# A change to a kernel

A Trainium2 kernel in raw Bass for eight cores. Each change is traced through the code before it is run; then its result is given, and at the end why.

## The kernel

This version passes the check below.

~~~python
import itertools
from contextlib import ExitStack
import concourse.bass as bass
from concourse import mybir
ALU = mybir.AluOpType
ACT = mybir.ActivationFunctionType
AX = mybir.AxisListType
F32 = mybir.dt.float32
P = 128
LAYERS = 2
RANK = 2
CORES = 8
TB = 128
SB = 2
MATS = TB
BATCHES = TB // MATS
PIECES = 1
SIDE = 128
PAIRS = SIDE // SB
GROUP = 8
GROUPS = SIDE // GROUP
GROUP_PAIRS = GROUP // SB
STEP = 32
STEP_GROUPS = STEP // GROUP
STEP_PAIRS = STEP // SB
ROUNDS = SIDE // STEP
SLOTS = 3
RINGS = 2
K_SLOTS = 8
FIRSTS = RANK + 1
DEPTHS = {"dve": 3, "pool": 3}
WARMUPS = 20
PARTS = 2
EXTRA = 8
AHEAD = 5
LENT = 57
PHASES = (("k", 0), ("q", 0), ("q", 1), ("k", 1))
def build(nc, x, base, q_factors, k_factors, out):
    STRIPS, HALVES = x.shape[:2]
    M = base.shape[2]
    FACTORS = FIRSTS + RANK * M
    E = P // M
    BLOCKS = STRIPS // PAIRS
    PIECE = SIDE // E
    PIECE_PAIRS = PIECE // SB
    TILES = [(h, bl) for h in range(HALVES) for bl in range(BLOCKS)]
    STEPS = [(tile, p, r) for tile in range(len(TILES)) for p in range(len(PHASES)) for r in range(ROUNDS)]
    K_STEPS = [step for step, (_, p, _) in enumerate(STEPS) if PHASES[p][0] == "k"]
    assert x.shape[2] == 1 and TB == SIDE and STEP == 2 * PIECE
    early, late = range(PIECE), range(PIECE, STEP)
    items = {
        "dve": [("piece", (layer, bl)) for layer, bl in ((0, 0), (1, 0), (0, 1), (1, 1))],
        "pool": [("rows", (h, layer, r, those)) for h in range(HALVES) for layer in range(LAYERS)
                 for r in range(ROUNDS) for those in (early, late)],
    }
    SENT_STEPS = 2
    X_AT = (0, PAIRS + EXTRA)
    Y_AT = (PAIRS, EXTRA)
    AHEAD_CHUNKS = EXTRA // GROUP_PAIRS
    def falling(tile, p):
        return PHASES[p][0] == "k" and (tile + (p > 0)) % 2 == 1 and (tile, p) != (len(TILES) - 1, len(PHASES) - 1)
    def chunk(tile, p, b):
        return GROUPS - 1 - b if falling(tile, p) else b
    def in_order(step, slots):
        if falling(*STEPS[step][:2]):
            return range(STEP_GROUPS - slots.stop, STEP_GROUPS - slots.start)
        return slots
    def chunks_of(step):
        if step == 0:
            return [("dve", range(slot, slot + 1)) for slot in range(STEP_GROUPS)]
        tile, p, _ = STEPS[step - 1]
        if p % 2 == 0:
            return [("dve", in_order(step, slots)) for slots in (range(0, 2), range(2, 4))]
        chunks = [("act", range(0, 2)), ("pool", range(2, 3)), ("dve", range(3, 4))]
        if tile < BLOCKS:
            chunks = [("act", range(0, 3)), ("dve", range(3, 4))]
        return [(b, in_order(step, slots)) for b, slots in chunks]
    with ExitStack() as ctx:
        def sb(name, shape):
            return ctx.enter_context(nc.sbuf_tensor(name, shape, F32))
        def sem(name):
            return ctx.enter_context(nc.semaphore(name))
        region = sb("tile", [P, 2 * PAIRS + EXTRA, SIDE, SB])
        ring = sb("ring", [P, RINGS, STEP, M, E])
        q_table = sb("q_table", [P, LAYERS, ROUNDS, STEP, M])
        k_table = sb("k_table", [P, K_SLOTS, STEP, M])
        same_e = sb("same_e", [P, E])
        same_m = sb("same_m", [P, M])
        same_m_of_piece = sb("same_m_of_piece", [P, M])
        base_sb = sb("base_sb", [P, LAYERS, M])
        pool_factors = sb("pool_factors", [P, DEPTHS["pool"], PIECE, FACTORS])
        pool_diag = sb("pool_diag", [P, PIECE, M])
        def lend(first, *sizes):
            room = region[:, first:, :, :].rearrange("p a t w -> p (a t w)")
            ends = list(itertools.accumulate(sizes))
            return [room[:, end - size:end] for size, end in zip(sizes, ends)]
        columns = nc.dram_tensor("columns", [LAYERS, BLOCKS, E, M, PIECE * M], F32).ap()
        prod = ctx.enter_context(nc.psum_tensor("prod", [P, SLOTS, GROUP, P], F32))
        mask = ctx.enter_context(nc.psum_tensor("mask", [P, E], F32))
        idle = ctx.enter_context(nc.psum_tensor("idle", [P, PIECE * M], F32))
        to_all, first_factors, ident, warm = lend(PAIRS + LENT, E * P, PIECE * FACTORS, P, 1)
        *late_factors, dve_diag, pieces = lend(2 * PAIRS, *[PIECE * FACTORS] * 2, PIECE * M, 2 * PIECE * M)
        diags = {"dve": dve_diag.rearrange("p (r n) -> p r n", n=M), "pool": pool_diag}
        pieces = pieces.rearrange("p (i r n) -> p i r n", i=2, n=M)
        factors = {"dve": [f.rearrange("p (r f) -> p r f", f=FACTORS) for f in (first_factors, *late_factors)],
                   "pool": [pool_factors[:, i, :, :] for i in range(DEPTHS["pool"])]}
        def factors_of(b, i):
            return 1 if b == "dve" and i == DEPTHS[b] else i % DEPTHS[b]
        third = prod[:, SLOTS - 1, :, :].rearrange("p j t -> p (j t)")
        half_table, bank = PIECE * M, GROUP * P // 2
        sent_to = [idle[:, :half_table], third[:, :half_table],
                   third[:, bank:bank + half_table], third[:, bank + half_table:bank + 2 * half_table]]
        base_loaded = sem("base_loaded")
        x_loaded = [sem(f"x_loaded{c}") for c in range(GROUPS)]
        stored = [sem(f"stored{c}") for c in range(GROUPS)]
        factors_loaded = {b: [sem(f"{b}_factors_loaded{i}") for i in range(DEPTHS[b])] for b in items}
        ident_zero = sem("ident_zero")
        ident_ready = sem("ident_ready")
        masks_ready = sem("masks_ready")
        base_ready = sem("base_ready")
        warmed = sem("warmed")
        to_all_ready = sem("to_all_ready")
        sent = sem("sent")
        sent_copied = sem("sent_copied")
        multiplied_out = {b: sem(f"{b}_multiplied_out") for b in items}
        summed = {b: sem(f"{b}_summed") for b in items}
        built = {b: sem(f"{b}_built") for b in items}
        saved = [sem(f"saved{i}") for i in range(LAYERS * BLOCKS)]
        k_loaded = [sem(f"k_loaded{i}") for i in range(K_SLOTS)]
        filled = {b: [sem(f"{b}_filled{i}") for i in range(RINGS)] for b in ("dve", "act", "pool")}
        multiplied = sem("multiplied")
        act_evac = sem("act_evac")
        dve_evac = sem("dve_evac")
        part_multiplied = sem("part_multiplied")
        part_added = sem("part_added")
        def group(tile, p, b):
            return (tile * len(PHASES) + p) * GROUPS + b
        def evacuated(tile, p, b):
            return (act_evac, dve_evac)[p % 2], (tile * 2 + p // 2) * GROUPS + b + 1
        def filled_by(step, slot):
            b = next(b for b, slots in chunks_of(step) if slot in slots)
            before = sum(o == b for s in range(step % RINGS, step, RINGS) for o, _ in chunks_of(s))
            those = [slots for o, slots in chunks_of(step) if o == b]
            return filled[b][step % RINGS], before + next(i for i, slots in enumerate(those) if slot in slots) + 1
        def wait_spread(eng, step):
            for _, slots in chunks_of(step):
                eng.wait_ge(*filled_by(step, slots[0]))
        def built_by(b, kind, what):
            return built[b], items[b].index((kind, what)) + 1
        def k_slot(step):
            return K_STEPS.index(step) % K_SLOTS
        def k_loads(step):
            return K_STEPS.index(step) // K_SLOTS + (k_slot(step) >= SENT_STEPS)
        def table_of(step):
            tile, p, r = STEPS[step]
            kind, layer = PHASES[p]
            return k_table[:, k_slot(step), :, :] if kind == "k" else q_table[:, layer, r, :, :]
        def factor_dmas(b, i):
            return E if items[b][i][0] == "piece" else 1
        def factors_there(b, i):
            those = [o for o in range(i + 1) if factors_of(b, o) == factors_of(b, i)]
            return factors_loaded[b][factors_of(b, i)], sum(factor_dmas(b, o) for o in those) * 16
        def make(eng, b, i):
            kind, what = items[b][i]
            count = PIECE
            sums = i * (2 if kind == "rows" else 1)
            diag, factor = diags[b][:, :, :], factors[b][factors_of(b, i)]
            first = factor[:, :, :RANK].rearrange("p r (f o) -> p r f o", o=1).broadcast_to([P, count, RANK, M])
            of_diag = factor[:, :, RANK:FIRSTS].broadcast_to([P, count, M])
            second = factor[:, :, FIRSTS:].rearrange("p r (f n) -> p r f n", f=RANK)
            same = same_m_of_piece if kind == "piece" else same_m
            if kind == "piece":
                entries = pieces[:, i % 2, :, :]
            else:
                h, layer, r, those = what
                entries = q_table[:, layer, r, those.start:those.stop, :]
            eng.wait_ge(*factors_there(b, i))
            if i:
                eng.wait_ge(built[b], i)
            eng.tensor_tensor(diag, same[:, :].rearrange("p (o n) -> p o n", o=1).broadcast_to([P, count, M]),
                              of_diag, ALU.mult).then_inc(multiplied_out[b], 1)
            eng.tensor_tensor(second, second, first, ALU.mult).then_inc(multiplied_out[b], 1)
            if kind == "piece" and i >= 2:
                eng.wait_ge(saved[i - 2], 16)
                eng.wait_ge(sent, SENT_STEPS * 2)
            if kind == "rows":
                eng.wait_ge(base_ready, 1)
                eng.wait_ge(multiplied_out[b], i * 2 + 1)
                eng.tensor_tensor(diag, diag, base_sb[:, layer, :].rearrange("p (o n) -> p o n", o=1).broadcast_to(
                    [P, count, M]), ALU.add).then_inc(summed[b], 1)
                sums += 1
                if h:
                    wait_spread(eng, STEPS.index((h * BLOCKS - 1, PHASES.index(("q", layer)), r)))
            eng.wait_ge(multiplied_out[b], i * 2 + 2)
            eng.tensor_tensor(entries, second[:, :, 0, :], second[:, :, 1, :], ALU.add).then_inc(summed[b], 1)
            eng.wait_ge(summed[b], sums + 1)
            eng.tensor_tensor(entries, entries, diag, ALU.add).then_inc(built[b], 1)
        def ready_to_spread(eng, step, slots):
            tile, p, r = STEPS[step]
            if step >= RINGS:
                before = STEPS[step - RINGS]
                last = in_order(step - RINGS, slots)[-1]
                eng.wait_ge(multiplied, group(*before[:2], before[2] * STEP_GROUPS + last) + 1)
            if step == 0:
                eng.wait_ge(sent, slots[-1] * GROUP // PIECE + 1)
            elif step < SENT_STEPS:
                eng.wait_ge(sent_copied, step)
            elif PHASES[p][0] == "k":
                eng.wait_ge(k_loaded[k_slot(step)], k_loads(step) * 32)
            else:
                those = early if slots[-1] * GROUP < late.start else late
                eng.wait_ge(*built_by("pool", "rows", (TILES[tile][0], PHASES[p][1], r, those)))
        def matrices(slots):
            return slice(slots.start * GROUP, slots.stop * GROUP)
        def spread_e(step, slots, e):
            return ring[:, step % RINGS, matrices(slots), :, e], table_of(step)[:, matrices(slots), :]
        def spread_all(step, slots, of_e):
            shape, those = [P, len(slots) * GROUP, M, E], matrices(slots)
            table = table_of(step)[:, those, :]
            if step == 0:
                half = those.start // PIECE
                table = sent_to[half].rearrange("p (r n) -> p r n", n=M)[:, those.start - half * PIECE:
                                                                        those.stop - half * PIECE, :]
            return (ring[:, step % RINGS, those, :, :],
                    table.rearrange("p j (n o) -> p j n o", o=1).broadcast_to(shape),
                    of_e[:, :].rearrange("p (a b e) -> p a b e", a=1, b=1).broadcast_to(shape), ALU.mult)
        def tile_of(tile, p, b):
            kind, layer = PHASES[p]
            first = (Y_AT, X_AT)[layer][tile % 2]
            if kind == "k":
                first += chunk(tile, p, b) * GROUP_PAIRS
                return region[:, first:first + GROUP_PAIRS, :, :]
            return region[:, first:first + PAIRS, b * GROUP:(b + 1) * GROUP, :]
        def products(tile, p, b):
            v = prod[:, group(tile, p, b) % SLOTS, :, :]
            if PHASES[p][0] == "k":
                return v.rearrange("p (a w) t -> p a t w", w=SB)
            return v.rearrange("p t (a w) -> p a t w", w=SB)
        part_pairs = GROUP_PAIRS // PARTS
        def in_parts(tile, p, b):
            return group(tile, p, b) >= group(len(TILES), 0, 0) - SLOTS
        def parts_of(b):
            first = (b - (GROUPS - SLOTS)) * PARTS + 1
            return [(first + i, slice(i * part_pairs, (i + 1) * part_pairs)) for i in range(PARTS)]
        block = ctx.enter_context(nc.Block())
        def load_factors(eng, b, i, shares=range(E)):
            kind, what = items[b][i]
            before = [o for o in range(i) if factors_of(b, o) == factors_of(b, i)]
            if before:
                eng.wait_ge(built[b], before[-1] + 1)
            there, loaded = factors[b][factors_of(b, i)], factors_loaded[b][factors_of(b, i)]
            if kind == "rows":
                h, layer, r, those = what
                first = r * STEP + those.start
                eng.dma_start(there.rearrange("p r f -> p (r f)"),
                              q_factors[layer, h, 0][:, first * FACTORS:(first + PIECE) * FACTORS]
                              ).then_inc(loaded, 16)
            else:
                layer, bl = what
                for share in shares:
                    first = bl * PAIRS + share * PIECE_PAIRS
                    some = k_factors[layer, first:first + PIECE_PAIRS, 0, :, :].rearrange("a (m e) f -> e m a f", e=E)
                    eng.dma_start(there[share * M:(share + 1) * M, :, :].rearrange("p (a w) f -> p a (w f)", w=SB),
                                  some[0]).then_inc(loaded, 16)
        @block.sync
        def _(sp):
            def strips(of, tile, those):
                h, bl = TILES[tile]
                first = bl * PAIRS
                return of[first + those.start:first + those.stop, h, 0, :, :, :].rearrange("a p t w -> p a t w")
            def load_x(tile, b):
                c = chunk(tile, 0, b)
                those = slice(c * GROUP_PAIRS, (c + 1) * GROUP_PAIRS)
                first = X_AT[tile % 2] + those.start
                sp.dma_start(region[:, first:first + GROUP_PAIRS, :, :], strips(x, tile, those)
                             ).then_inc(x_loaded[b], 16)
            def store(tile, b):
                first = chunk(tile, 3, b) * GROUP_PAIRS
                if not in_parts(tile, 3, b):
                    sp.wait_ge(*evacuated(tile, 3, b))
                    sp.dma_start(strips(out, tile, slice(first, first + GROUP_PAIRS)), tile_of(tile, 3, b)
                                 ).then_inc(stored[b], 16)
                    return
                for n, part in parts_of(b):
                    sp.wait_ge(part_added, n)
                    sp.dma_start(strips(out, tile, slice(first + part.start, first + part.stop)),
                                 tile_of(tile, 3, b)[:, part, :, :]).then_inc(stored[b], 16)
            def save(n):
                layer, bl = items["dve"][n][1]
                sp.wait_ge(built["dve"], n + 1)
                sp.dma_start(columns[layer, bl].rearrange("e m f -> (e m) f"),
                             pieces[:, n % 2, :, :].rearrange("p r n -> p (r n)")).then_inc(saved[n], 16)
            def load_columns(i):
                step = K_STEPS[i]
                tile, p, r = STEPS[step]
                what = PHASES[p][1], TILES[tile][1]
                if i >= K_SLOTS:
                    wait_spread(sp, K_STEPS[i - K_SLOTS])
                sp.wait_ge(saved[items["dve"].index(("piece", what))], 16)
                for half in range(STEP // PIECE):
                    some = columns[what[0], what[1], (ROUNDS - 1 - r if falling(tile, p) else r) * (STEP // PIECE) + half]
                    sp.dma_start(k_table[:, i % K_SLOTS, half * PIECE:(half + 1) * PIECE, :].rearrange("p r n -> p (r n)"),
                                 some.rearrange("m (o f) -> m o f", o=1).broadcast_to([M, E, PIECE * M])
                                 ).then_inc(k_loaded[i % K_SLOTS], 16)
            def load_first_x(c):
                if c >= AHEAD:
                    sp.wait_ge(x_loaded[c - AHEAD], 16)
                load_x(0, c)
            load_factors(sp, "dve", 0, range(E // 2))
            for c in range(3):
                load_first_x(c)
            load_factors(sp, "pool", 0)
            sp.dma_start(base_sb[:, :, :], base.rearrange("l p n -> p l n")).then_inc(base_loaded, 16)
            save(0)
            load_first_x(3)
            load_first_x(4)
            load_columns(2)
            load_first_x(5)
            load_columns(3)
            load_factors(sp, "pool", 1)
            for c in range(6, GROUPS):
                load_first_x(c)
                if c in (9, 12):
                    load_factors(sp, "pool", c // 3 - 1)
            for i in range(4, 7):
                load_factors(sp, "pool", i)
            load_factors(sp, "dve", 1)
            load_factors(sp, "dve", 2)
            for i in range(7, 2 * LAYERS * ROUNDS):
                load_factors(sp, "pool", i)
            save(1)
            for i in range(K_SLOTS // 2, K_SLOTS):
                load_columns(i)
            load_factors(sp, "dve", 3)
            save(2)
            save(3)
            for step, (tile, p, r) in enumerate(STEPS):
                if p in (1, 2):
                    i = (2 * tile + p) * ROUNDS + r
                    if K_SLOTS <= i < len(K_STEPS):
                        load_columns(i)
                if p in (1, 2) and tile % BLOCKS == BLOCKS - 1 and tile + 1 < len(TILES):
                    for half in range(2):
                        load_factors(sp, "pool", ((TILES[tile + 1][0] * LAYERS + p - 1) * ROUNDS + r) * 2 + half)
                if p == 2 and r == ROUNDS - 1 and tile + 1 < len(TILES):
                    for b in range(AHEAD_CHUNKS):
                        if tile:
                            sp.wait_ge(stored[GROUPS - 1 - b], tile * 16)
                        load_x(tile + 1, b)
                if p == 3:
                    for b in range(r * STEP_GROUPS, (r + 1) * STEP_GROUPS):
                        if tile + 1 < len(TILES) and b + AHEAD_CHUNKS < GROUPS:
                            sp.wait_ge(multiplied, group(tile, p, b) + 1)
                            load_x(tile + 1, b + AHEAD_CHUNKS)
                        store(tile, b)
            for c in range(GROUPS):
                sp.wait_ge(stored[c], (len(TILES) + (PARTS - 1) * in_parts(len(TILES) - 1, 3, c)) * 16)
        @block.gpsimd
        def _(pool):
            pool.memset(ident[:, :], 0.0).then_inc(ident_zero, 1)
            pool.wait_ge(ident_zero, 1)
            pool.affine_select(out=ident[:, :], in_=ident[:, :], compare_op=ALU.not_equal, fill=1.0,
                               base=0, pattern=[[-1, P]], channel_multiplier=1).then_inc(ident_ready, 1)
            pool.wait_ge(masks_ready, 4)
            for i in range(len(items["pool"])):
                make(pool, "pool", i)
            for step in range(1, len(STEPS)):
                for b, slots in chunks_of(step):
                    if b == "pool":
                        ready_to_spread(pool, step, slots)
                        pool.tensor_tensor(*spread_all(step, slots, same_e)).then_inc(filled["pool"][step % RINGS], 1)
        @block.vector
        def _(dve):
            def spread(step):
                for b, slots in chunks_of(step):
                    if b == "dve":
                        ready_to_spread(dve, step, slots)
                        dve.tensor_tensor(*spread_all(step, slots, mask if step else same_e)).then_inc(filled["dve"][step % RINGS], 1)
            def evacuate(tile, p, b):
                there = tile_of(tile, p, b)
                if in_parts(tile, p, b):
                    for n, part in parts_of(b):
                        dve.wait_ge(part_multiplied, n)
                        dve.tensor_tensor(there[:, part, :, :], products(tile, p, b)[:, part, :, :],
                                          there[:, part, :, :], ALU.add).then_inc(part_added, 1)
                    return
                dve.wait_ge(multiplied, group(tile, p, b) + 1)
                dve.tensor_tensor(there, products(tile, p, b), there, ALU.add).then_inc(dve_evac, 1)
            dve.wait_ge(ident_ready, 1)
            dve.tensor_reduce(same_m[:, :], ident[:, :].rearrange("p (m e) -> p m e", e=E), AX.X, ALU.add
                              ).then_inc(masks_ready, 1)
            dve.tensor_reduce(same_e[:, :], ident[:, :].rearrange("p (m e) -> p e m", e=E), AX.X, ALU.add
                              ).then_inc(masks_ready, 1)
            dve.tensor_reduce(mask[:, :], ident[:, :].rearrange("p (m e) -> p e m", e=E), AX.X, ALU.add
                              ).then_inc(masks_ready, 1)
            dve.tensor_reduce(same_m_of_piece[:, :], ident[:, :].rearrange("p (e m) -> p m e", e=E), AX.X, ALU.add
                              ).then_inc(masks_ready, 1)
            dve.wait_ge(masks_ready, 4)
            dve.tensor_copy(to_all.rearrange("p (s e) -> p s e", e=E),
                            ident[:, :].rearrange("p (s o) -> p s o", o=1).broadcast_to([P, P, E])
                            ).then_inc(to_all_ready, 1)
            make(dve, "dve", 0)
            spread(0)
            dve.wait_ge(base_loaded, 16)
            dve.tensor_tensor(base_sb[:, :, :], base_sb[:, :, :],
                              same_m[:, :].rearrange("p (o n) -> p o n", o=1).broadcast_to([P, LAYERS, M]),
                              ALU.add).then_inc(base_ready, 1)
            for step, (tile, p, r) in enumerate(STEPS):
                if p % 2 == 0:
                    spread(step + 1)
                    if (tile, p) == (0, 2) and r < LAYERS * BLOCKS - 1:
                        make(dve, "dve", r + 1)
                    continue
                if r == 0:
                    dve.wait_ge(*evacuated(tile, p - 1, GROUPS - 1))
                for s in range(STEP_GROUPS):
                    evacuate(tile, p, r * STEP_GROUPS + s)
                    if s == 1 and step + 1 < len(STEPS):
                        spread(step + 1)
        @block.scalar
        def _(act):
            def spread(step):
                for b, slots in chunks_of(step):
                    if b == "act":
                        ready_to_spread(act, step, slots)
                        for e in range(E):
                            dst, src = spread_e(step, slots, e)
                            last = act.activation(dst, src, ACT.Copy, scale=same_e[:, e:e + 1])
                        last.then_inc(filled["act"][step % RINGS], 1)
            def evacuate(tile, p, b):
                if p == 0 and tile and b >= AHEAD_CHUNKS:
                    act.wait_ge(stored[b - AHEAD_CHUNKS], tile * 16)
                if group(tile, p, b) == LENT // GROUP_PAIRS:
                    act.wait_ge(built["dve"], 1)
                    act.wait_ge(sent, SENT_STEPS * 2)
                act.wait_ge(multiplied, group(tile, p, b) + 1)
                act.activation(tile_of(tile, p, b), products(tile, p, b), ACT.Copy).then_inc(act_evac, 1)
            load_factors(act, "dve", 0, range(E // 2, E))
            act.wait_ge(masks_ready, 4)
            act.activation(warm[:, :], same_e[:, :1], ACT.Copy).then_inc(warmed, 1)
            act.wait_ge(warmed, 1)
            act.wait_ge(sent, SENT_STEPS * 2)
            act.activation(k_table[:, 1, :, :].rearrange("p r n -> p (r n)"), third[:, bank:bank + 2 * half_table], ACT.Copy
                           ).then_inc(sent_copied, 1)
            for step, (tile, p, r) in enumerate(STEPS):
                if p % 2 == 0:
                    for s in range(STEP_GROUPS):
                        evacuate(tile, p, r * STEP_GROUPS + s)
                elif step + 1 < len(STEPS):
                    spread(step + 1)
        @block.tensor
        def _(pe):
            pe.wait_ge(ident_ready, 1)
            for j in range(WARMUPS):
                pe.matmul(idle[:, :P], ident[:, :], ident[:, :], start=True, stop=True)
            def send(step):
                if step == 0:
                    pe.wait_ge(to_all_ready, 1)
                    pe.wait_ge(*built_by("dve", "piece", (0, 0)))
                for half in range(2):
                    share = step * 2 + half
                    pe.matmul(sent_to[share], to_all[:, share * P:(share + 1) * P],
                              pieces[:, 0, :, :].rearrange("p r n -> p (r n)"),
                              start=True, stop=True).then_inc(sent, 1)
            send(0)
            for step, (tile, p, r) in enumerate(STEPS):
                kind, layer = PHASES[p]
                first = (X_AT, Y_AT)[layer][tile % 2]
                src = region[:, first:first + PAIRS, :, :]
                for s in range(STEP_GROUPS):
                    b = r * STEP_GROUPS + s
                    g = group(tile, p, b)
                    slot = in_order(step, range(s, s + 1))[0]
                    if s in [in_order(step, slots)[0] for _, slots in chunks_of(step)]:
                        pe.wait_ge(*filled_by(step, slot))
                    if g >= SLOTS:
                        pe.wait_ge(*evacuated(*divmod((g - SLOTS) // GROUPS, len(PHASES)), (g - SLOTS) % GROUPS))
                    if p == 0:
                        pe.wait_ge(x_loaded[b], tile * 16 + 16)
                    if p == 2:
                        pe.wait_ge(*evacuated(tile, 1, b))
                    if g == 1:
                        send(1)
                    if g == SLOTS - 1:
                        pe.wait_ge(*filled_by(0, STEP_GROUPS - 1))
                        pe.wait_ge(sent_copied, 1)
                    for j in range(GROUP):
                        at = chunk(tile, p, b) * GROUP + j
                        cols = src[:, at // SB, :, at % SB] if kind == "k" else src[:, :, at, :]
                        last = pe.matmul(prod[:, g % SLOTS, j, :], ring[:, step % RINGS, slot * GROUP + j, :, :].rearrange(
                            "p n e -> p (n e)"), cols, start=True, stop=True)
                        if in_parts(tile, p, b) and (j + 1) % (part_pairs * SB) == 0:
                            last.then_inc(part_multiplied, 1)
                    if not in_parts(tile, p, b):
                        last.then_inc(multiplied, 1)
def kernel(**inputs):
    import numpy as np
    import concourse.bacc as bacc
    from concourse.bass_utils import run_bass_kernel_spmd
    _, M, T, S = inputs["x"].shape
    E = P // M
    HALVES = T // E // TB
    STRIPS = S // CORES // SB
    arrays = [{} for _ in range(CORES)]
    nc = bacc.Bacc("TRN2", target_bir_lowering=False, num_devices=1)
    def dram(name, every):
        for core, a in enumerate(every):
            arrays[core][name] = a
        return nc.dram_tensor(name, every[0].shape, F32, kind="ExternalInput").ap()
    def layers(part):
        return np.stack([np.asarray(inputs[f"L{l}_conv_{part}"]) for l in range(LAYERS)]).squeeze()
    def own(a):
        return [np.ascontiguousarray(c) for c in a]
    xs = np.asarray(inputs["x"]).reshape(M, E, HALVES, BATCHES, MATS, CORES, STRIPS, SB)
    x = dram("x_tiles", own(xs.transpose(5, 6, 2, 3, 0, 1, 4, 7).reshape(CORES, STRIPS, HALVES, BATCHES, P, MATS, SB)))
    base = dram("base", [np.repeat(layers("w"), E, axis=1)] * CORES)
    def factors(kind):
        first = np.concatenate([layers(kind + "w1"), layers(kind + "dd")[:, :, None]], axis=2)
        second = layers(kind + "w2")
        first = first.transpose(3, 0, 1, 2)
        second = np.broadcast_to(second.reshape(1, *second.shape[:2], RANK * M), (*first.shape[:3], RANK * M))
        return np.concatenate([first, second], axis=3)
    q = factors("q").reshape(M, LAYERS, E, HALVES, PIECES, -1).transpose(1, 3, 4, 0, 2, 5)
    q_factors = dram("q_factors", [np.ascontiguousarray(q).reshape(LAYERS, HALVES, PIECES, P, -1)] * CORES)
    k = factors("k").reshape(M, LAYERS, CORES, STRIPS, PIECES, -1).transpose(2, 1, 3, 4, 0, 5)
    k_factors = dram("k_factors", own(np.repeat(k, E, axis=4)))
    out = nc.dram_tensor("out_tiles", x.shape, F32, kind="ExternalOutput").ap()
    build(nc, x, base, q_factors, k_factors, out)
    r = run_bass_kernel_spmd(nc, arrays, core_ids=list(range(CORES)))
    ys = np.stack([r.results[c]["out_tiles"] for c in range(CORES)])
    ys = ys.reshape(CORES, STRIPS, HALVES, BATCHES, M, E, MATS, SB).transpose(4, 5, 2, 3, 6, 0, 1, 7)
    return np.ascontiguousarray(ys).reshape(1, M, T, S)
~~~

## The check

Each version is built for the chip and then run in the instruction-level simulator with its race detector on. The run must end, and the outputs must be finite and agree with the reference within bounds. A version can fail by a data race, a semaphore race, a deadlock, NaN or inf, wrong values, a read of memory that it has not written, or a refusal by the build. The simulator fills memory that was never written with NaN and refuses most reads of bytes that still belong to an earlier tile.

## Change 1, to the kernel above

~~~diff
--- before.py
+++ after.py
@@ -6,7 +6,9 @@
 ACT = mybir.ActivationFunctionType
 AX = mybir.AxisListType
 F32 = mybir.dt.float32
-P = 128
+P = 64
+FULL = 128
+SIDES = FULL // P
 LAYERS = 2
 RANK = 2
 CORES = 8
@@ -20,6 +22,8 @@
 GROUP = 8
 GROUPS = SIDE // GROUP
 GROUP_PAIRS = GROUP // SB
+GROUP_ROWS = GROUP // SIDES
+HALF = SIDE // SIDES
 STEP = 32
 STEP_GROUPS = STEP // GROUP
 STEP_PAIRS = STEP // SB
@@ -30,27 +34,28 @@
 FIRSTS = RANK + 1
 DEPTHS = {"dve": 3, "pool": 3}
 WARMUPS = 20
-PARTS = 2
-EXTRA = 8
+PARTS = 1
+EXTRA = 24
 AHEAD = 5
-LENT = 57
 PHASES = (("k", 0), ("q", 0), ("q", 1), ("k", 1))
 def build(nc, x, base, q_factors, k_factors, out):
     STRIPS, HALVES = x.shape[:2]
     M = base.shape[2]
     FACTORS = FIRSTS + RANK * M
     E = P // M
+    ALL_E = SIDES * E
     BLOCKS = STRIPS // PAIRS
-    PIECE = SIDE // E
+    BANDS = HALVES // SIDES
+    PIECE = SIDE // ALL_E
     PIECE_PAIRS = PIECE // SB
-    TILES = [(h, bl) for h in range(HALVES) for bl in range(BLOCKS)]
+    TILES = [(h, bl) for h in range(BANDS) for bl in range(BLOCKS)]
     STEPS = [(tile, p, r) for tile in range(len(TILES)) for p in range(len(PHASES)) for r in range(ROUNDS)]
     K_STEPS = [step for step, (_, p, _) in enumerate(STEPS) if PHASES[p][0] == "k"]
     assert x.shape[2] == 1 and TB == SIDE and STEP == 2 * PIECE
     early, late = range(PIECE), range(PIECE, STEP)
     items = {
         "dve": [("piece", (layer, bl)) for layer, bl in ((0, 0), (1, 0), (0, 1), (1, 1))],
-        "pool": [("rows", (h, layer, r, those)) for h in range(HALVES) for layer in range(LAYERS)
+        "pool": [("rows", (h, layer, r, those)) for h in range(BANDS) for layer in range(LAYERS)
                  for r in range(ROUNDS) for those in (early, late)],
     }
     SENT_STEPS = 2
@@ -80,34 +85,32 @@
             return ctx.enter_context(nc.sbuf_tensor(name, shape, F32))
         def sem(name):
             return ctx.enter_context(nc.semaphore(name))
-        region = sb("tile", [P, 2 * PAIRS + EXTRA, SIDE, SB])
-        ring = sb("ring", [P, RINGS, STEP, M, E])
-        q_table = sb("q_table", [P, LAYERS, ROUNDS, STEP, M])
-        k_table = sb("k_table", [P, K_SLOTS, STEP, M])
-        same_e = sb("same_e", [P, E])
-        same_m = sb("same_m", [P, M])
-        same_m_of_piece = sb("same_m_of_piece", [P, M])
-        base_sb = sb("base_sb", [P, LAYERS, M])
-        pool_factors = sb("pool_factors", [P, DEPTHS["pool"], PIECE, FACTORS])
-        pool_diag = sb("pool_diag", [P, PIECE, M])
-        def lend(first, *sizes):
-            room = region[:, first:, :, :].rearrange("p a t w -> p (a t w)")
-            ends = list(itertools.accumulate(sizes))
-            return [room[:, end - size:end] for size, end in zip(sizes, ends)]
-        columns = nc.dram_tensor("columns", [LAYERS, BLOCKS, E, M, PIECE * M], F32).ap()
-        prod = ctx.enter_context(nc.psum_tensor("prod", [P, SLOTS, GROUP, P], F32))
-        mask = ctx.enter_context(nc.psum_tensor("mask", [P, E], F32))
-        idle = ctx.enter_context(nc.psum_tensor("idle", [P, PIECE * M], F32))
-        to_all, first_factors, ident, warm = lend(PAIRS + LENT, E * P, PIECE * FACTORS, P, 1)
-        *late_factors, dve_diag, pieces = lend(2 * PAIRS, *[PIECE * FACTORS] * 2, PIECE * M, 2 * PIECE * M)
+        region = sb("tile", [FULL, 2 * PAIRS + EXTRA, SIDE, SB])
+        ring = sb("ring", [FULL, RINGS, STEP, M, E])
+        q_table = sb("q_table", [FULL, LAYERS, ROUNDS, STEP, M])
+        k_table = sb("k_table", [FULL, K_SLOTS, STEP, M])
+        same_e = sb("same_e", [FULL, E])
+        same_m = sb("same_m", [FULL, M])
+        same_m_of_piece = sb("same_m_of_piece", [FULL, M])
+        base_sb = sb("base_sb", [FULL, LAYERS, M])
+        pool_factors = sb("pool_factors", [FULL, DEPTHS["pool"], PIECE, FACTORS])
+        pool_diag = sb("pool_diag", [FULL, PIECE, M])
+        columns = nc.dram_tensor("columns", [LAYERS, BLOCKS, M, ALL_E, PIECE * M], F32).ap()
+        prod = ctx.enter_context(nc.psum_tensor("prod", [FULL, SLOTS, SIDES, GROUP * SIDE // SIDES], F32))
+        mask = ctx.enter_context(nc.psum_tensor("mask", [FULL, E], F32))
+        idle = ctx.enter_context(nc.psum_tensor("idle", [FULL, PIECE * M], F32))
+        room = region[:, 2 * PAIRS:, :, :].rearrange("p a t w -> p (a t w)")
+        sizes = [SENT_STEPS * 2 * FULL, FULL, 1, PIECE * M, 2 * PIECE * M] + [PIECE * FACTORS] * DEPTHS["dve"]
+        ends = list(itertools.accumulate(sizes))
+        to_all, ident, warm, dve_diag, pieces, *dve_factors = [room[:, end - size:end] for size, end in zip(sizes, ends)]
         diags = {"dve": dve_diag.rearrange("p (r n) -> p r n", n=M), "pool": pool_diag}
         pieces = pieces.rearrange("p (i r n) -> p i r n", i=2, n=M)
-        factors = {"dve": [f.rearrange("p (r f) -> p r f", f=FACTORS) for f in (first_factors, *late_factors)],
+        factors = {"dve": [f.rearrange("p (r f) -> p r f", f=FACTORS) for f in dve_factors],
                    "pool": [pool_factors[:, i, :, :] for i in range(DEPTHS["pool"])]}
         def factors_of(b, i):
             return 1 if b == "dve" and i == DEPTHS[b] else i % DEPTHS[b]
-        third = prod[:, SLOTS - 1, :, :].rearrange("p j t -> p (j t)")
-        half_table, bank = PIECE * M, GROUP * P // 2
+        third = prod[:, SLOTS - 1, :, :].rearrange("p a f -> p (a f)")
+        half_table, bank = PIECE * M, GROUP * SIDE // 2
         sent_to = [idle[:, :half_table], third[:, :half_table],
                    third[:, bank:bank + half_table], third[:, bank + half_table:bank + 2 * half_table]]
         base_loaded = sem("base_loaded")
@@ -156,7 +159,8 @@
             kind, layer = PHASES[p]
             return k_table[:, k_slot(step), :, :] if kind == "k" else q_table[:, layer, r, :, :]
         def factor_dmas(b, i):
-            return E if items[b][i][0] == "piece" else 1
+            kind, what = items[b][i]
+            return ALL_E if kind == "piece" else SIDES * (1, SIDES)[what[1]]
         def factors_there(b, i):
             those = [o for o in range(i + 1) if factors_of(b, o) == factors_of(b, i)]
             return factors_loaded[b][factors_of(b, i)], sum(factor_dmas(b, o) for o in those) * 16
@@ -165,8 +169,8 @@
             count = PIECE
             sums = i * (2 if kind == "rows" else 1)
             diag, factor = diags[b][:, :, :], factors[b][factors_of(b, i)]
-            first = factor[:, :, :RANK].rearrange("p r (f o) -> p r f o", o=1).broadcast_to([P, count, RANK, M])
-            of_diag = factor[:, :, RANK:FIRSTS].broadcast_to([P, count, M])
+            first = factor[:, :, :RANK].rearrange("p r (f o) -> p r f o", o=1).broadcast_to([FULL, count, RANK, M])
+            of_diag = factor[:, :, RANK:FIRSTS].broadcast_to([FULL, count, M])
             second = factor[:, :, FIRSTS:].rearrange("p r (f n) -> p r f n", f=RANK)
             same = same_m_of_piece if kind == "piece" else same_m
             if kind == "piece":
@@ -177,7 +181,7 @@
             eng.wait_ge(*factors_there(b, i))
             if i:
                 eng.wait_ge(built[b], i)
-            eng.tensor_tensor(diag, same[:, :].rearrange("p (o n) -> p o n", o=1).broadcast_to([P, count, M]),
+            eng.tensor_tensor(diag, same[:, :].rearrange("p (o n) -> p o n", o=1).broadcast_to([FULL, count, M]),
                               of_diag, ALU.mult).then_inc(multiplied_out[b], 1)
             eng.tensor_tensor(second, second, first, ALU.mult).then_inc(multiplied_out[b], 1)
             if kind == "piece" and i >= 2:
@@ -187,7 +191,7 @@
                 eng.wait_ge(base_ready, 1)
                 eng.wait_ge(multiplied_out[b], i * 2 + 1)
                 eng.tensor_tensor(diag, diag, base_sb[:, layer, :].rearrange("p (o n) -> p o n", o=1).broadcast_to(
-                    [P, count, M]), ALU.add).then_inc(summed[b], 1)
+                    [FULL, count, M]), ALU.add).then_inc(summed[b], 1)
                 sums += 1
                 if h:
                     wait_spread(eng, STEPS.index((h * BLOCKS - 1, PHASES.index(("q", layer)), r)))
@@ -215,7 +219,7 @@
         def spread_e(step, slots, e):
             return ring[:, step % RINGS, matrices(slots), :, e], table_of(step)[:, matrices(slots), :]
         def spread_all(step, slots, of_e):
-            shape, those = [P, len(slots) * GROUP, M, E], matrices(slots)
+            shape, those = [FULL, len(slots) * GROUP, M, E], matrices(slots)
             table = table_of(step)[:, those, :]
             if step == 0:
                 half = those.start // PIECE
@@ -230,12 +234,13 @@
             if kind == "k":
                 first += chunk(tile, p, b) * GROUP_PAIRS
                 return region[:, first:first + GROUP_PAIRS, :, :]
-            return region[:, first:first + PAIRS, b * GROUP:(b + 1) * GROUP, :]
+            there = region[:, first:first + PAIRS, :, :].rearrange("p k (a r) w -> p a k r w", a=SIDES)
+            return there[:, :, :, b * GROUP_ROWS:(b + 1) * GROUP_ROWS, :].rearrange("p a k r w -> p a k (r w)")
         def products(tile, p, b):
             v = prod[:, group(tile, p, b) % SLOTS, :, :]
             if PHASES[p][0] == "k":
-                return v.rearrange("p (a w) t -> p a t w", w=SB)
-            return v.rearrange("p t (a w) -> p a t w", w=SB)
+                return v.rearrange("p a (r k w) -> p k (a r) w", k=GROUP_PAIRS, w=SB)
+            return v.rearrange("p a (k c) -> p a k c", c=GROUP_ROWS * SB)
         part_pairs = GROUP_PAIRS // PARTS
         def in_parts(tile, p, b):
             return group(tile, p, b) >= group(len(TILES), 0, 0) - SLOTS
@@ -243,7 +248,7 @@
             first = (b - (GROUPS - SLOTS)) * PARTS + 1
             return [(first + i, slice(i * part_pairs, (i + 1) * part_pairs)) for i in range(PARTS)]
         block = ctx.enter_context(nc.Block())
-        def load_factors(eng, b, i, shares=range(E)):
+        def load_factors(eng, b, i, shares=range(ALL_E)):
             kind, what = items[b][i]
             before = [o for o in range(i) if factors_of(b, o) == factors_of(b, i)]
             if before:
@@ -251,10 +256,18 @@
             there, loaded = factors[b][factors_of(b, i)], factors_loaded[b][factors_of(b, i)]
             if kind == "rows":
                 h, layer, r, those = what
-                first = r * STEP + those.start
-                eng.dma_start(there.rearrange("p r f -> p (r f)"),
-                              q_factors[layer, h, 0][:, first * FACTORS:(first + PIECE) * FACTORS]
-                              ).then_inc(loaded, 16)
+                first = (r * STEP + those.start) // SIDES * FACTORS
+                some = q_factors[layer, h * SIDES:(h + 1) * SIDES, 0].rearrange("h p (b f) -> h p b f", b=SIDES)
+                some = some[:, :, :, first:first + PIECE // SIDES * FACTORS].rearrange("h p b (g f) -> h p b g f", g=PIECE // GROUP)
+                there = there.rearrange("p (g b r) f -> p b g (r f)", b=SIDES, r=GROUP_ROWS)
+                for half in range(SIDES):
+                    if layer == 0:
+                        eng.dma_start(there[:, half, :, :], some[:, :, half, :, :].rearrange("h p g f -> (h p) g f")
+                                      ).then_inc(loaded, 16)
+                        continue
+                    for side in range(SIDES):
+                        eng.dma_start(there[side * P:(side + 1) * P, half, :, :], some[half, :, side, :, :]
+                                      ).then_inc(loaded, 16)
             else:
                 layer, bl = what
                 for share in shares:
@@ -267,7 +280,8 @@
             def strips(of, tile, those):
                 h, bl = TILES[tile]
                 first = bl * PAIRS
-                return of[first + those.start:first + those.stop, h, 0, :, :, :].rearrange("a p t w -> p a t w")
+                return of[first + those.start:first + those.stop, h * SIDES:(h + 1) * SIDES, 0, :, :, :].rearrange(
+                    "a h p t w -> (h p) a t w")
             def load_x(tile, b):
                 c = chunk(tile, 0, b)
                 those = slice(c * GROUP_PAIRS, (c + 1) * GROUP_PAIRS)
@@ -288,7 +302,7 @@
             def save(n):
                 layer, bl = items["dve"][n][1]
                 sp.wait_ge(built["dve"], n + 1)
-                sp.dma_start(columns[layer, bl].rearrange("e m f -> (e m) f"),
+                sp.dma_start(columns[layer, bl].rearrange("m s f -> s m f"),
                              pieces[:, n % 2, :, :].rearrange("p r n -> p (r n)")).then_inc(saved[n], 16)
             def load_columns(i):
                 step = K_STEPS[i]
@@ -297,20 +311,23 @@
                 if i >= K_SLOTS:
                     wait_spread(sp, K_STEPS[i - K_SLOTS])
                 sp.wait_ge(saved[items["dve"].index(("piece", what))], 16)
-                for half in range(STEP // PIECE):
-                    some = columns[what[0], what[1], (ROUNDS - 1 - r if falling(tile, p) else r) * (STEP // PIECE) + half]
-                    sp.dma_start(k_table[:, i % K_SLOTS, half * PIECE:(half + 1) * PIECE, :].rearrange("p r n -> p (r n)"),
-                                 some.rearrange("m (o f) -> m o f", o=1).broadcast_to([M, E, PIECE * M])
+                first = (ROUNDS - 1 - r if falling(tile, p) else r) * (STEP // PIECE)
+                some = columns[what[0], what[1], :, first:first + STEP // PIECE, :].rearrange("m s f -> m (s f)")
+                for side in range(SIDES):
+                    sp.dma_start(k_table[side * P:(side + 1) * P, i % K_SLOTS, :, :].rearrange("p r n -> p (r n)"),
+                                 some.rearrange("m (o f) -> m o f", o=1).broadcast_to([M, E, STEP * M])
                                  ).then_inc(k_loaded[i % K_SLOTS], 16)
             def load_first_x(c):
                 if c >= AHEAD:
                     sp.wait_ge(x_loaded[c - AHEAD], 16)
                 load_x(0, c)
-            load_factors(sp, "dve", 0, range(E // 2))
+            load_factors(sp, "dve", 0, range(ALL_E // 2))
             for c in range(3):
                 load_first_x(c)
             load_factors(sp, "pool", 0)
-            sp.dma_start(base_sb[:, :, :], base.rearrange("l p n -> p l n")).then_inc(base_loaded, 16)
+            for side in range(SIDES):
+                sp.dma_start(base_sb[side * P:(side + 1) * P, :, :], base.rearrange("l p n -> p l n")
+                             ).then_inc(base_loaded, 16)
             save(0)
             load_first_x(3)
             load_first_x(4)
@@ -342,11 +359,15 @@
                 if p in (1, 2) and tile % BLOCKS == BLOCKS - 1 and tile + 1 < len(TILES):
                     for half in range(2):
                         load_factors(sp, "pool", ((TILES[tile + 1][0] * LAYERS + p - 1) * ROUNDS + r) * 2 + half)
-                if p == 2 and r == ROUNDS - 1 and tile + 1 < len(TILES):
+                if p in (1, 2) and tile + 1 < len(TILES):
                     for b in range(AHEAD_CHUNKS):
-                        if tile:
+                        if not tile and (p, r) == (2, ROUNDS - 1):
+                            sp.wait_ge(saved[2], 16)
+                            sp.wait_ge(saved[3], 16)
+                            load_x(1, b)
+                        elif tile and b == (p - 1) * ROUNDS + r:
                             sp.wait_ge(stored[GROUPS - 1 - b], tile * 16)
-                        load_x(tile + 1, b)
+                            load_x(tile + 1, b)
                 if p == 3:
                     for b in range(r * STEP_GROUPS, (r + 1) * STEP_GROUPS):
                         if tile + 1 < len(TILES) and b + AHEAD_CHUNKS < GROUPS:
@@ -360,7 +381,7 @@
             pool.memset(ident[:, :], 0.0).then_inc(ident_zero, 1)
             pool.wait_ge(ident_zero, 1)
             pool.affine_select(out=ident[:, :], in_=ident[:, :], compare_op=ALU.not_equal, fill=1.0,
-                               base=0, pattern=[[-1, P]], channel_multiplier=1).then_inc(ident_ready, 1)
+                               base=0, pattern=[[-1, FULL]], channel_multiplier=1).then_inc(ident_ready, 1)
             pool.wait_ge(masks_ready, 4)
             for i in range(len(items["pool"])):
                 make(pool, "pool", i)
@@ -387,23 +408,25 @@
                 dve.wait_ge(multiplied, group(tile, p, b) + 1)
                 dve.tensor_tensor(there, products(tile, p, b), there, ALU.add).then_inc(dve_evac, 1)
             dve.wait_ge(ident_ready, 1)
-            dve.tensor_reduce(same_m[:, :], ident[:, :].rearrange("p (m e) -> p m e", e=E), AX.X, ALU.add
+            dve.tensor_reduce(same_m[:, :], ident[:, :].rearrange("p (i m e) -> p m i e", i=SIDES, e=E), AX.XY, ALU.add
                               ).then_inc(masks_ready, 1)
             dve.tensor_reduce(same_e[:, :], ident[:, :].rearrange("p (m e) -> p e m", e=E), AX.X, ALU.add
                               ).then_inc(masks_ready, 1)
             dve.tensor_reduce(mask[:, :], ident[:, :].rearrange("p (m e) -> p e m", e=E), AX.X, ALU.add
                               ).then_inc(masks_ready, 1)
-            dve.tensor_reduce(same_m_of_piece[:, :], ident[:, :].rearrange("p (e m) -> p m e", e=E), AX.X, ALU.add
+            dve.tensor_reduce(same_m_of_piece[:, :], ident[:, :].rearrange("p (s m) -> p m s", m=M), AX.X, ALU.add
                               ).then_inc(masks_ready, 1)
             dve.wait_ge(masks_ready, 4)
-            dve.tensor_copy(to_all.rearrange("p (s e) -> p s e", e=E),
-                            ident[:, :].rearrange("p (s o) -> p s o", o=1).broadcast_to([P, P, E])
-                            ).then_inc(to_all_ready, 1)
+            for side in range(SIDES):
+                some = ident[:, :SENT_STEPS * 2 * M].rearrange("p (s m o) -> p s m o", m=M, o=1)
+                there = to_all.rearrange("p (s i n) -> p s i n", i=SIDES, n=P)[:, :, side, :]
+                dve.tensor_copy(there.rearrange("p s (m e) -> p s m e", e=E),
+                                some.broadcast_to([FULL, SENT_STEPS * 2, M, E])).then_inc(to_all_ready, 1)
             make(dve, "dve", 0)
             spread(0)
-            dve.wait_ge(base_loaded, 16)
+            dve.wait_ge(base_loaded, SIDES * 16)
             dve.tensor_tensor(base_sb[:, :, :], base_sb[:, :, :],
-                              same_m[:, :].rearrange("p (o n) -> p o n", o=1).broadcast_to([P, LAYERS, M]),
+                              same_m[:, :].rearrange("p (o n) -> p o n", o=1).broadcast_to([FULL, LAYERS, M]),
                               ALU.add).then_inc(base_ready, 1)
             for step, (tile, p, r) in enumerate(STEPS):
                 if p % 2 == 0:
@@ -430,12 +453,9 @@
             def evacuate(tile, p, b):
                 if p == 0 and tile and b >= AHEAD_CHUNKS:
                     act.wait_ge(stored[b - AHEAD_CHUNKS], tile * 16)
-                if group(tile, p, b) == LENT // GROUP_PAIRS:
-                    act.wait_ge(built["dve"], 1)
-                    act.wait_ge(sent, SENT_STEPS * 2)
                 act.wait_ge(multiplied, group(tile, p, b) + 1)
                 act.activation(tile_of(tile, p, b), products(tile, p, b), ACT.Copy).then_inc(act_evac, 1)
-            load_factors(act, "dve", 0, range(E // 2, E))
+            load_factors(act, "dve", 0, range(ALL_E // 2, ALL_E))
             act.wait_ge(masks_ready, 4)
             act.activation(warm[:, :], same_e[:, :1], ACT.Copy).then_inc(warmed, 1)
             act.wait_ge(warmed, 1)
@@ -452,14 +472,14 @@
         def _(pe):
             pe.wait_ge(ident_ready, 1)
             for j in range(WARMUPS):
-                pe.matmul(idle[:, :P], ident[:, :], ident[:, :], start=True, stop=True)
+                pe.matmul(idle[:, :FULL], ident[:, :], ident[:, :], start=True, stop=True)
             def send(step):
                 if step == 0:
-                    pe.wait_ge(to_all_ready, 1)
+                    pe.wait_ge(to_all_ready, SIDES)
                     pe.wait_ge(*built_by("dve", "piece", (0, 0)))
                 for half in range(2):
                     share = step * 2 + half
-                    pe.matmul(sent_to[share], to_all[:, share * P:(share + 1) * P],
+                    pe.matmul(sent_to[share], to_all[:, share * FULL:(share + 1) * FULL],
                               pieces[:, 0, :, :].rearrange("p r n -> p (r n)"),
                               start=True, stop=True).then_inc(sent, 1)
             send(0)
@@ -485,10 +505,20 @@
                         pe.wait_ge(*filled_by(0, STEP_GROUPS - 1))
                         pe.wait_ge(sent_copied, 1)
                     for j in range(GROUP):
-                        at = chunk(tile, p, b) * GROUP + j
-                        cols = src[:, at // SB, :, at % SB] if kind == "k" else src[:, :, at, :]
-                        last = pe.matmul(prod[:, g % SLOTS, j, :], ring[:, step % RINGS, slot * GROUP + j, :, :].rearrange(
-                            "p n e -> p (n e)"), cols, start=True, stop=True)
+                        mat = ring[:, step % RINGS, slot * GROUP + j, :, :].rearrange("p n e -> p (n e)")
+                        for half in range(SIDES) if kind == "k" else [j // GROUP_ROWS]:
+                            for side in range(SIDES):
+                                here, other = (slice(i * P, (i + 1) * P) for i in (side, half))
+                                there = prod[other, g % SLOTS, side, :]
+                                if kind == "k":
+                                    at = chunk(tile, p, b) * GROUP + j
+                                    some = src[here, at // SB, half * HALF:(half + 1) * HALF, at % SB]
+                                    there = there.rearrange("p (r j) -> p r j", j=GROUP)[:, :, j]
+                                else:
+                                    at = b * GROUP_ROWS + j % GROUP_ROWS
+                                    some = src[here, :, half * HALF + at, :]
+                                    there = there.rearrange("p (k r w) -> p k r w", r=GROUP_ROWS, w=SB)[:, :, j % GROUP_ROWS, :]
+                                last = pe.matmul(there, mat[here, :], some, start=True, stop=True)
                         if in_parts(tile, p, b) and (j + 1) % (part_pairs * SB) == 0:
                             last.then_inc(part_multiplied, 1)
                     if not in_parts(tile, p, b):
~~~

### Trace

1. Hunks in order.
- Constants: `P=64`, `FULL=128`, `SIDES=2`, `GROUP_ROWS=4`, `HALF=64`, `PARTS=1`, `EXTRA=24`. `LENT` goes.
- The assert `STEP == 2 * PIECE` gives PIECE=16, so M=16, E=4 and ALL_E=8. TILES now run over BANDS.
- SBUF tensors get FULL partitions. `columns` becomes [.., M, ALL_E, ..] and `prod` becomes [128,3,2,512]. All scratch moves to region rows 128 and up.
- `factor_dmas`, `make`, `spread_all`, `tile_of`, `products` and `load_factors` are reshaped.
- `strips`, `save`, `load_columns` and the base load are reshaped.
- The early `load_x(tile+1, b)` is spread over phases 1 and 2.
- Masks, `to_all`, warmups, `send` and the matmul loop are rewritten for 64x64 products. The `LENT` waits go.

2. Space in bytes per partition. Region is 152·256·4 = 155648. Ring is 16384, and q_table and k_table are 16384 each, giving 204800. Adding same_e 16, same_m 64, same_m_of_piece 64, base 128, pool_factors 6720 and pool_diag 1024 gives 212816. The limit is about 208 KiB, so it fits. PSUM: prod is 12288 (six banks), mask 16, idle 1024. Scratch is 512+128+1+256+512+1680 = 3089 floats of 24·256 = 6144, which is rows 128..140.

3. Are the matmuls legal, and do row tiles meet in a bank? `pe.matmul(there, mat[here, :], some` uses K=64 at partition 0 or 64, with output at partition 0 or 64. The output is `prod[other, g % SLOTS, side, :]`, where one side is exactly 2 KiB. Row tile `side` always writes bank `side`, while `half` selects the column tile. The Trainium skill's PSUM page forbids different row tiles in one bank and allows different column tiles; `side` as the bank index closes this. N is 64 in k phases and 128 in q phases.

4. Do k products land right? For half=1, side=0, the X partitions 0..63 with t=64+r give partitions 64..127, bank 0, element r·8+j. `products` reads (r k w), so j=2k+w, and writes t = side·64+r. The halves swap. In q phases, j=5 gives half 1 and row 1, written at (k r w). `tile_of` puts it at t=side·64+4b+r, the same swap. Layer 1 swaps back, so the values agree.

5. Do the q factors follow the swap? Layer 0 loads index g·8+half·4+r from t=half·64+first+4g+r on partitions (h p). Layer 1 loads `there[side...]` from `some[half, :, side]`, where half is now h. That matches the swapped Y. The DMA counts are 2 and 4, equal to `SIDES * (1, SIDES)[what[1]]`.

6. k path. `save` sends partition s·16+m to columns[m, s]. `load_columns` reads two s values per step, side by side, into both 64-partition sides. Two DMAs match `k_loads(step) * 32`. `to_all` has share·128 + side·64 + m·4+e equal to ident[k, share·16+m], and both copies are counted by `wait_ge(to_all_ready, SIDES)`. Base waits for 32. These close.

7. Scratch lifetime. `load_x(1, b)` for b=0..5 writes rows 148 down to 128, over all scratch. It waits on `saved[2]` and `saved[3]`. Those need built[dve] 3 and 4; items 2 and 3 wait `sent >= 4`, and the warmups precede the sends. Act's `warm` write precedes its evacuations, on which DVE waits before phase 1. With everything above row 128, no `LENT` wait is missed.

8. Region reuse. For tile 1, X is 88..151 and Y is 24..87. `load_x(1, b+6)` at b=0 writes rows 124..127 after multiplied(0,3,0), and that phase reads chunk 15 = rows 124..127. Act's b=6 writes rows 60..63 after `stored[0] >= 16`. `load_x(2, 0)` writes rows 0..3, stored by tile 0 as b=15, and waits `stored[15] >= 16`. The data bytes are guarded.

9. PARTS=1: part_pairs=4, so one increment comes at j=7, with parts n = 1, 2, 3 for b = 13, 14, 15. In the final wait the factor `PARTS - 1` is 0. This agrees.

10. The same early load raises a semaphore. Is `x_loaded[b]` for tile t consumed before tile t+1 increments it? PE waits `x_loaded[b], tile * 16 + 16`. The code carries pool factors for later h, so BANDS of 2 and four tiles are taken; the input shape itself is not printed.
- Tile 1, p=1, r=0: SP does `load_columns(12)`, which waits for the spread of K_STEPS[4] (tile 0, p 3).
- Pool items 16 and 17 wait built 14 and 15, both from h=0. Next comes `stored[15] >= 16`, which follows group 63, and then `load_x(2, 0)`.
- PE waits for `x_loaded[0] >= 32` only at group 64. No SP wait follows from it.

11. Other trips. At tile 1, r=1, item 19 waits built 17, whose maker waits for the spread of (1,1,0). That spread follows multiplied groups of tile 1, so b=1 and later are ordered there. At tile 2 no factor loads occur. `load_columns(20+r)` waits for K_STEPS[12+r], all tile 1 phase 3, and `stored[15-b] >= 32` is tile 1's. So `load_x(3, 0..3)` may go before PE has passed `x_loaded[b] >= 48` for tile 2. At p=2, `load_columns(24)` waits for K_STEPS[16], step 32, whose spread needs only step 30, so b=4 is also open, and likewise b=5 behind `load_columns(25)`.

12. Could queue order close it? Both loads are issued by SP, but the skill's DMA page says completion is not FIFO per issuing engine, and that two DMAs in flight on one semaphore can jointly meet a wait. The earlier placement, at p=2, r=3 for every b, had `load_columns(27)` wait for K_STEPS[19] (step 35), which needs multiplied step 33, past the PE waits on the early chunks. Moving the loads removed that order.

13. Weighing. Layout, space, banks and counts trace clean, and no deadlock appears since the waited stores are already issued. The fault found is the wait at `x_loaded[0] >= 32`, then `x_loaded[0..5] >= 48`: increments of the next tile's load are unordered with them. In simulated time the older load is long done, so values should stay right; only the race check would object. The forecast is a semaphore race, with doubt about how strictly increments from one queue are treated.

Verdict before the run: it fails with a semaphore race (chance of passing: 40 in 100).

### Result

The version passed the check.

## Why change 1 passed

A near version failed with a data race:

~~~text
RaceCondition: Single-core race (core 0)
WRITE(tile) without proper synchronization with prior op READ(tile) that updates saved3 to 16, but this WRITE only waited on saved3 >= 0. Both are SDMA packets (numbered per (queue, engine) ring, over the whole run, in the order their producers registered them): prior is packets on HWDGE queue of SP (qSPDynamicHW) engines 0,1,2,3,4,5,6,7 (#109 on engine 0); current is packets on HWDGE queue of SP (qSPDynamicHW) engines 0,1,2,3,4,5,6,7,8,9,10,11,12,13,14,15 (#118 on engine 0): the two DMAs spray these bytes over their engines differently (or the simulator does not know which engine moves which  [cut]
[cut]
~~~

From that version to this one (the hunks that bear on the fault; 2 others are left out):

~~~diff
--- before.py
+++ after.py
@@ -97,17 +96,15 @@
         pool_factors = sb("pool_factors", [FULL, DEPTHS["pool"], PIECE, FACTORS])
         pool_diag = sb("pool_diag", [FULL, PIECE, M])
-        def lend(first, *sizes):
-            room = region[:, first:, :, :].rearrange("p a t w -> p (a t w)")
-            ends = list(itertools.accumulate(sizes))
-            return [room[:, end - size:end] for size, end in zip(sizes, ends)]
         columns = nc.dram_tensor("columns", [LAYERS, BLOCKS, M, ALL_E, PIECE * M], F32).ap()
         prod = ctx.enter_context(nc.psum_tensor("prod", [FULL, SLOTS, SIDES, GROUP * SIDE // SIDES], F32))
         mask = ctx.enter_context(nc.psum_tensor("mask", [FULL, E], F32))
         idle = ctx.enter_context(nc.psum_tensor("idle", [FULL, PIECE * M], F32))
-        to_all, first_factors, ident, warm = lend(PAIRS + LENT, SENT_STEPS * 2 * FULL, PIECE * FACTORS, FULL, 1)
-        *late_factors, dve_diag, pieces = lend(2 * PAIRS, *[PIECE * FACTORS] * 2, PIECE * M, 2 * PIECE * M)
+        room = region[:, 2 * PAIRS:, :, :].rearrange("p a t w -> p (a t w)")
+        sizes = [SENT_STEPS * 2 * FULL, FULL, 1, PIECE * M, 2 * PIECE * M] + [PIECE * FACTORS] * DEPTHS["dve"]
+        ends = list(itertools.accumulate(sizes))
+        to_all, ident, warm, dve_diag, pieces, *dve_factors = [room[:, end - size:end] for size, end in zip(sizes, ends)]
         diags = {"dve": dve_diag.rearrange("p (r n) -> p r n", n=M), "pool": pool_diag}
         pieces = pieces.rearrange("p (i r n) -> p i r n", i=2, n=M)
-        factors = {"dve": [f.rearrange("p (r f) -> p r f", f=FACTORS) for f in (first_factors, *late_factors)],
+        factors = {"dve": [f.rearrange("p (r f) -> p r f", f=FACTORS) for f in dve_factors],
                    "pool": [pool_factors[:, i, :, :] for i in range(DEPTHS["pool"])]}
         def factors_of(b, i):
@@ -363,9 +360,13 @@
                     for half in range(2):
                         load_factors(sp, "pool", ((TILES[tile + 1][0] * LAYERS + p - 1) * ROUNDS + r) * 2 + half)
-                if p == 2 and r == ROUNDS - 1 and tile + 1 < len(TILES):
+                if p in (1, 2) and tile + 1 < len(TILES):
                     for b in range(AHEAD_CHUNKS):
-                        if tile:
+                        if not tile and (p, r) == (2, ROUNDS - 1):
+                            sp.wait_ge(saved[2], 16)
+                            sp.wait_ge(saved[3], 16)
+                            load_x(1, b)
+                        elif tile and b == (p - 1) * ROUNDS + r:
                             sp.wait_ge(stored[GROUPS - 1 - b], tile * 16)
-                        load_x(tile + 1, b)
+                            load_x(tile + 1, b)
                 if p == 3:
                     for b in range(r * STEP_GROUPS, (r + 1) * STEP_GROUPS):
~~~

The easiest break is `load_x(1, b)`, which overwrites scratch that `save(3)` may still be reading. `save(3)` reads the second half of `pieces`, in region rows 132 and 133. `load_x(1, 4)` writes rows 132 to 135. The line that holds is `sp.wait_ge(saved[3], 16)`, placed before the load.

The near version issued `load_x(tile + 1, b)` for tile 0 with no such wait. There the same half sat in rows 134 and 135, under one of those early loads (which one depends on that version's `EXTRA`, which is not printed). Its message names that pair of accesses, with `saved3 >= 0`. `saved[2]` was already covered there, because `load_columns(8)` waits for it.

The kernel before the change had no `saved[3]` wait ahead of that load either. Its `save` used the outer dimension `(e m)` of 128, likely giving the same 16-engine spray as the load. The DMA page says that on one queue of one engine, a later descriptor's completion means an earlier one has finished reading. The new `"m s f -> s m f"` has outer size 8. By the page's rule for k, and by the message, `save` then uses engines 0 to 7 while the load uses 0 to 15. That protection is gone and only the semaphore orders the two.

On a chip. No chip run of this version is shown, and a pass in the simulator leaves that open.

The trace in hindsight. Steps 12 and 13 went wrong. What steps 10 and 11 say of PE's progress holds, but step 10 says of `stored[15] >= 16` that it "follows group 63", and treats it only as evidence about that progress. What that wait says about earlier DMAs was never checked.

`load_x(tile, b)` is issued before `store(tile - 1, GROUPS - 1 - b)` on the same SP queue. The DMA page says each engine's semaphore increment lands only after every earlier write from that engine. If the store uses all 16 engines like the load (likely, given the same 128-partition shape), `sp.wait_ge(stored[GROUPS - 1 - b], tile * 16)` means the older load's `x_loaded[b]` count is complete. Only then is `load_x(tile + 1, b)` issued, so its increments cannot help meet the older wait.

Step 12 used the no-FIFO rule and missed this one. Step 7 quoted the `saved` waits but traced them to `built` and `sent`. It never named the DMA read of `pieces` or the changed spray.

To carry over. When a DMA's outer dimension changes, recompute which engines it uses, and check whether a later overwrite of its source had been ordered only by a shared ring. Before calling two loads on one semaphore unordered, check what a wait on a DMA issued between them already guarantees.
